# A change to a kernel

A Trainium2 kernel in raw Bass. Each change is traced through the code before it is run; then its result is given, and at the end why.

## The inputs

From the reference program:

~~~python
kernel_name = 'mk_cond_resid_d2_seqx_r2_36115d'
_drawn_inputs = setup_inputs
def setup_inputs(seed: int=0):
    np.random.seed(seed)
    _w = jnp.asarray
    def _rec_inputs():
        import jax
        import jax.numpy as jnp
        _rk = jax.random.key(seed)
        x = -7.109e-05 + 0.9999 * jax.random.normal(jax.random.fold_in(_rk, 1), (32, 128, 1024), jnp.float32)
        _lenS = 128 - jax.random.randint(jax.random.fold_in(_rk, 7), (32,), 0, max(1, 128 // 4) + 1, jnp.int32)
        _lenS2 = 128 - jax.random.randint(jax.random.fold_in(_rk, 8), (32,), 0, max(1, 128 // 4) + 1, jnp.int32)
        itok_B_1_198 = jax.random.randint(jax.random.fold_in(_rk, 11), (32,), 1, 199, jnp.int32)
        cond_1 = jax.random.uniform(jax.random.fold_in(_rk, 12), (32, 1), jnp.float32, 0.0, 1.37214)
        return (x, itok_B_1_198, cond_1)
    x, itok_B_1_198, cond_1 = _rec_inputs()
    def _L0_cond_setup():
        import jax, jax.numpy as jnp
        import numpy as np
        B, C, T = (128, 128, 1024)
        S, D = (200, 128)
        key = jax.random.key(seed)
        k1, k2, k3 = jax.random.split(key, 3)
        x = jax.random.normal(k1, (B, C, T), dtype=jnp.float32)
        conditions = jax.random.randint(k2, (B,), 0, S, dtype=jnp.int64)
        weights = jax.random.normal(k3, (S, C, D), dtype=jnp.float32) / jnp.sqrt(jnp.float32(C))
        return {'x': x, 'conditions': conditions, 'weights': weights}
    _L0_cond_all = _L0_cond_setup()
    _L0_cond_in = {k: v for k, v in _L0_cond_all.items() if k in ('weights',)}
    del _L0_cond_all
    def _L1_cond_setup():
        import jax, jax.numpy as jnp
        import numpy as np
        B, S, D_MODEL, NHEAD = (4, 1024, 1024, 16)
        HEAD_DIM = D_MODEL // NHEAD
        key = jax.random.key(seed)
        ks = jax.random.split(key, 6)
        scale = 1.0 / np.sqrt(D_MODEL)
        return {'hidden_states': jax.random.normal(ks[0], (B, S, D_MODEL), dtype=jnp.float32), 'attention_precision': jax.random.uniform(ks[1], (B, 1, 1), dtype=jnp.float32, minval=0.5, maxval=2.0), 'Wq': jax.random.normal(ks[2], (D_MODEL, D_MODEL), dtype=jnp.float32) * scale, 'Wk': jax.random.normal(ks[3], (D_MODEL, D_MODEL), dtype=jnp.float32) * scale, 'Wv': jax.random.normal(ks[4], (D_MODEL, D_MODEL), dtype=jnp.float32) * scale, 'Wo': jax.random.normal(ks[5], (D_MODEL, D_MODEL), dtype=jnp.float32) * scale}
    _L1_cond_all = _L1_cond_setup()
    _L1_cond_in = {k: v for k, v in _L1_cond_all.items() if k in ('Wq', 'Wk', 'Wv', 'Wo')}
    del _L1_cond_all
    return {'x': x, 'itok_B_1_198': itok_B_1_198, 'cond_1': cond_1, 'L0_cond_weights': _L0_cond_in['weights'], 'L1_cond_Wq': _L1_cond_in['Wq'], 'L1_cond_Wk': _L1_cond_in['Wk'], 'L1_cond_Wv': _L1_cond_in['Wv'], 'L1_cond_Wo': _L1_cond_in['Wo']}
def setup_inputs(seed=0):
    import zlib
    import numpy as np
    out = dict(_drawn_inputs(seed))
    spreads = {}
    factors = {}
    for name, (base, spread) in spreads.items():
        noise = np.random.default_rng([zlib.crc32(name.encode()), seed]).standard_normal(out[name].shape)
        drawn = base * np.exp(spread * noise) if base else spread * noise
        out[name] = jnp.asarray(drawn.astype(out[name].dtype))
    for name, factor in factors.items():
        out[name] = (out[name] * factor).astype(out[name].dtype)
    return out
~~~

## The kernel

This version passes the check below. Parts that the changes do not touch are left out, as marked.

~~~python
from contextlib import ExitStack
import numpy as np
import concourse.bass as bass
from concourse import mybir
B, S, D, H, HD = 32, 128, 1024, 16, 64
GB = 4
NG = B // GB
T = GB * S
DC = D // 128
NC = 4
NW = 200
NEG = -3.0e38
NGRP = 2 * NG
STEPS = 64
PAIR = 28
NP = B // 2
T_SEV = 64
T_ATT = T_SEV + PAIR * (NP - 2)
T_END = T_ATT + NGRP * STEPS
N_OUT = GB * 2
T_PAIR = T_END + N_OUT * DC
NPAIR = (NG - 1) * GB // 2
T_OUT = T_PAIR + NPAIR * PAIR
TICK = 4
T_START = -14
GROUP = (7, 0, 1, 2, 3, 4, 5, 6, 6, 7, 0, 1, 2, 3, 4, 5)
class At:
    def __init__(self):
        self.due = {}
    def put(self, t, item):
        self.due.setdefault(round(t * TICK), []).append(item)
    def __call__(self, tick):
        return self.due.get(tick, ())
def cond_attention(nc, x, idx, cond, w0, wq, wk, wv, wo, mask_d, ident_d, out):
    f32, f32r, i32 = mybir.dt.float32, mybir.dt.float32r, mybir.dt.int32
    ACT, ALU, AX = mybir.ActivationFunctionType, mybir.AluOpType, mybir.AxisListType.X
    pe, act, dve, pool, sp = nc.tensor, nc.scalar, nc.vector, nc.gpsimd, nc.sync
# ... lines 38 to 43 left out
    at_d = nc.dram_tensor("at_scratch", [NG, 128, DC * T], f32).ap()
    woh_d = nc.dram_tensor("woh_scratch", [8, 128, 4 * 512], f32).ap()
    wol_d = nc.dram_tensor("wol_scratch", [8, 128, 4 * 512], f32).ap()
    with ExitStack() as ctx:
# ... lines 48 to 51 left out
        def sem(name):
            return ctx.enter_context(nc.semaphore(name))
# ... lines 54 to 61 left out
        WSH, WSL = [None] * 7, [None] * 7
# ... lines 63 to 95 left out
        with ExitStack() as early:
            BH = sb("BH", [128, 4, 512], f32r, early)
            BL = sb("BL", [128, 4, 512], f32r, early)
# ... lines 99 to 123 left out
        with nc.sbuf_tensor("t_TB", [128, 4, 8, 32], f32) as tile:
            TB = tile
            with nc.sbuf_tensor("t_PT2", [128, GB, 256], f32) as tile:
                PT2 = tile
        WEL = sb("WEL", [128, 4, 512], f32r)
        PT = sb("PT", [128, GB, 256])
        xr = [sb(f"xr{n}", [128, D]) for n in range(2)]
# ... lines 131 to 137 left out
        with nc.sbuf_tensor("t_PS", [128, 8, 2, 128], f32r) as tile:
            PS = tile
# ... lines 140 to 143 left out
        with nc.sbuf_tensor("t_WR", [128, 2, 512], f32) as tile:
            WR = tile
# ... lines 146 to 152 left out
        pe_q, pe_k, pe_v, pe_o = sem("q_block"), sem("k_block"), sem("v_block"), sem("o_block")
        pe_sc, pe_pv = sem("scores"), sem("values")
        pe_a, pe_b = sem("l0_product"), sem("l0_turned")
        act_w, dve_w = sem("w_high"), sem("w_low")
        act_q, dve_q = sem("q_high"), sem("q_low")
        act_k, dve_k = sem("k_high"), sem("k_low")
        act_v, act_vh, pool_vl = sem("v_out"), sem("v_high"), sem("v_low")
        pool_wi, act_wh, pool_wl = sem("l0_w_plus"), sem("l0_w_high"), sem("l0_w_low")
        act_xh, dve_xl, pool_xl, act_x1 = sem("l0_x_high"), sem("l0_x_low_dve"), sem("l0_x_low_pool"), sem("l0_x1")
        act_X, act_XR, dve_X, dve_XR = sem("x_high"), sem("x_raw"), sem("x_low"), sem("x_raw_rest")
        dve_T, act_T, dve_TL, l_T = sem("wv_sum"), sem("wv_sum_high"), sem("wv_sum_low"), [sem(f"load_wv{n}") for n in range(2)]
        pool_Z, act_S, dve_S = sem("x_sum"), sem("x_sum_high"), sem("x_sum_low")
        pe_P, act_r, dve_g = sem("v_product"), sem("v_first_product"), sem("v_gathered")
        act_p, dve_p, s_p = sem("qk_high"), sem("qk_low"), sem("store_qk")
        l_p = [sem(f"load_qk{n}") for n in range(2)]
        l_W = [[sem(f"load_wq_wk{n}_{part}") for part in range(3)] for n in range(4)]
        l_W1 = sem("load_first_columns")
        act_Y, pool_Y = sem("y_high"), sem("y_low")
        dve_s, dve_m, act_e, dve_r = sem("masked"), sem("row_max"), sem("exp"), sem("row_recip")
        pool_n, dve_t = sem("normed"), sem("p_turned")
        act_pt, pool_pt, l_P = sem("pt_high"), sem("pt_low"), sem("load_pt")
        act_c, dve_M, pool_at = sem("at_other_rows"), sem("at_own_rows"), sem("at_out")
        dve_out = sem("out_row")
        dve_ix, dve_beta, pool_z = sem("index"), sem("beta"), sem("zeroed")
        l_ix, l_ident, l_mask, l_cond = sem("load_ix"), sem("load_ident"), sem("load_mask"), sem("load_cond")
        l_x = [sem(f"load_x{n}") for n in range(4)]
        l_w0 = [sem(f"load_w0_{n}") for n in range(4)]
        l_wv = [sem(f"load_wv_chunk{n}") for n in range(12)]
        l_XH = [sem(f"load_xh{n}") for n in range(2)]
        l_XL = [sem(f"load_xl{n}") for n in range(2)]
        l_V = [sem(f"load_v{n}") for n in range(2)]
        l_y = sem("load_y")
        l_x1 = [sem(f"load_x1_{n}") for n in range(4)]
        s_x1 = [sem(f"store_x1_{n}") for n in range(4)]
        s_xt = [sem(f"store_xt{n}") for n in range(2)]
        s_V = [sem(f"store_v{n}") for n in range(4)]
        s_at = [sem(f"store_at{k}") for k in range(2)]
        s_out = [sem(f"store_out{n}") for n in range(4)]
        l_rows = [sem(f"load_wo_rows{n}") for n in range(4)]
        pool_T = sem("wo_sum")
        act_O, dve_O, s_O = sem("wo_high"), sem("wo_low"), sem("store_wo")
# ... lines 194 to 200 left out
        mask_at, exp_at, recip_at, norm_at, turn_at, move_at, half_at, ptl_at, other_at, own_at, at_at = (At() for _ in range(11))
# ... lines 202 to 205 left out
        order, bank_of, before = [], {}, {}
# ... lines 207 to 262 left out
        for p in range(2, NP):
# ... lines 264 to 275 left out
        for p in range(2, NP):
# ... lines 277 to 307 left out
        for j in range(NGRP):
            t0 = T_ATT + STEPS * j
            for c in range(NC):
                n = 4 * j + c
                for i, kind in enumerate("qk"):
                    block(kind, n)
                    for d in range(DC):
                        step_at.put(t0 + 16 * c + 8 * i + d, (kind, n, d))
                done = t0 + 16 * c + 8
                late = 2.5 if n else 0
                q_ev.put(done + late, n)
                ql_ev.put(done + late + 1, n)
                done += 8
                kh_ev.put(done + 0.25, n)
                kl_ev.put(done + 1, n)
                a = done + 5
                for u in range(GB):
                    k = u // 2
# ... lines 326 to 340 stand in the diff
                        pv_at.put(v, 2 * P + z)
                    other_at.put(v + 0.75, P)
                    own_at.put(own, P)
                    at_at.put(own + 1.25, P)
            if j and j != NG:
                for i in range(8):
                    X_load.put(t0 - STEPS + ((25.5, 41.5)[i // 4] if j in (1, NG + 1) else (9.5, 25.5, 41.5)[i // 3]), (j, i))
            for k in range(2):
                V_load.put(t0 + ((-11, 2.75)[k] if j == 0 else -38.5 + 16 * k if j == NG else -6.5), (j, k))
            for u in range(GB):
                v_split.put(t0 + ((17, 19, 27.75, 28.75)[u] if j == 0 else 3.75 + u + 14 * (u // 2)), (j, u))
        t = T_ATT + STEPS * (NG - 1)
        for d, item in ((41.5, (2, 1)), (41.5, (2, 0)), (57.5, (3, 1)), (57.5, (2, 2)), (73.5, (3, 2)), (73.5, (3, 0))):
            W_load.put(t + d, item)
        W1_load = At()
        for n in range(2):
            W1_load.put(t + 9.5 + 16 * n, n)
        for b in range(GB):
            t = T_END + (-70.5, -54.5, -38.5, -22.5)[b]
# ... lines 360 to 364 left out
        for o in range(N_OUT):
            x1_load.put(T_END + ((-4, -4, 8, 10)[o] if o < 4 else 8 * o - 20), o)
# ... lines 367 to 377 left out
        for k, high, low in ((3, -38.5, -54.5), (1, -22.5, -22.5), (0, -6.5, -6.5), (2, 9.5, 9.5),
                             (6, 27, 27), (5, 40, 40), (4, 50, 50), (7, 62, 62)):
            O_fetch.put(T_END + high, (k, 0))
            O_fetch.put(T_END + low, (k, 1))
        yp_load, xp_load, S_add, A_high, A_low, R_at, f_at, c_at, x_at, o_store = (At() for _ in range(10))
        for q in range(NPAIR):
            t = T_PAIR + PAIR * q
            early = t - PAIR
            yp_load.put(T_END + (24, 34)[q] if q < 2 else t - PAIR - 8, q)
# ... lines 387 to 431 left out
        def wv_tile(wi):
            half, d = divmod(wi, DC)
            k, d = divmod(d, 4)
            high, low = ((WSH[(0, 2)[k]], WSL[(0, 2)[k]]) if half == 0 else (BH, BL) if k == 0 else (WSH[6], WSL[6]))
            return high[:, d, :], low[:, d, :]
# ... lines 437 to 439 left out
        T_SLOT = (4, 3, 1, 5)
# ... lines 441 to 464 left out
        def first_columns(tile, n):
            flat = tile[0][:].rearrange("p d t -> p (d t)")
            return flat[:, 1024 * n:1024 * n + 1024].rearrange("p (d e) -> p d e", d=DC)
        def x_at_(j):
            return j % 2 if j < NG else (j + 1) % 2
        OPERAND = (0, 4, 1, 5, 3, 2, 6)
        def batches(q):
            b0 = GB * GROUP[NG + 1 + q // 2] + 2 * (q % 2)
            return b0, b0 + 1
        def operand(q, i):
            if q % 2:
                halves = XH[1][:, i, :], XL[1][:, i, :]
            elif i < 4:
                halves = VH[1][:, i, :], VL[1][:, i, :]
            elif i < 6:
                halves = tuple(t[:, 2 * (i - 4):2 * (i - 4) + 2, :].rearrange("p u s -> p (u s)") for t in (PTH, PTL))
# ... lines 481 to 502 stand in the diff
            return LATE[:, P % 2, 0:256].rearrange("p (u q) -> p u q", u=2)
        def w_sum(i):
            return wo_tile((0, 6, 2, 5, 4, 7, 3)[i])
        def p_bank(q, i):
            which = (0, 1, 0, 1, 2, 1, 2)[i]
            return PJ[which] if q % 2 else (LP, SC[0], SC[1])[which]
        def y_half(q, k):
            if q % 2:
                return Y1[:, 4 * k:4 * k + 4, :].rearrange("p d (b s) -> p d b s", b=2)
            return (PP[:].rearrange("p u h k -> p (u h k)"), PT[:].rearrange("p u k -> p (u k)"))[k].rearrange("p (d b s) -> p d b s", d=4, b=2)
        def sums(i):
            return (WR[:, 0, :], WR[:, 1, :], None, AC[:].rearrange("p k u s -> p (k u s)"))[i].rearrange("p (d s) -> p d s", d=4)
        def raw_operand(q, i):
            if i < 3:
                b, k = ((0, 0), (0, 1), (1, 1))[i]
                return y_half(q, k)[:, :, b, :]
# ... lines 519 to 521 left out
        def x1_half(q, b, half):
            tile = R1[:, b, :] if q % 2 else xr[b][:]
            return tile[:, half * 512:(half + 1) * 512]
        def out_tile(o):
            return LATE[:, o % 4, :] if o % 4 >= 2 else xr[0][:, 512 * (o % 2):512 * (o % 2) + 512]
        def wo_rows(place):
            return xr[place // 2][:, 512 * (place % 2):512 * (place % 2) + 512]
# ... lines 529 to 532 left out
        def wo_half(k, low):
            return wo_tile(k)[low].bitcast(f32).rearrange("p d e -> p (d e)")
        def qk_piece(m):
            if m < 16:
                return PR[m % 2][:], PRH[:], PRL[:]
            return xr[m % 2][:, 0:512], OH[:], OL[:]
        def y_piece(y):
            return xr[0][:].rearrange("p (d s) -> p d s", d=DC)
        def loads_of(j):
            return sum(x_at_(k) == x_at_(j) for k in range(1, j + 1) if k != NG)
        def pe_wait_bank(kind, item):
# ... lines 544 to 549 left out
            elif kind == "k":
                pe.wait_ge(dve_k, 2 * i + 2)
            elif kind == "v":
# ... lines 553 to 555 left out
        def three(bank, lh, ll, rh, rl, first, last, goes_on=False):
            pe.matmul(bank, lh, rh, start=first, stop=False, skip_group_check=goes_on)
            pe.matmul(bank, lh, rl, start=False, stop=False, skip_group_check=goes_on)
            return pe.matmul(bank, ll, rh, start=False, stop=last, skip_group_check=goes_on)
# ... lines 560 to 571 left out
        def pe_step(kind, item, d):
# ... lines 573 to 577 left out
            if d == 0:
                pe_wait_bank(kind, item)
                if item == 0 and kind == "q":
                    pe.wait_ge(act_v, 2 * GB + NP - 3)
                    pe.wait_ge(dve_g, 5 * (NP - 3))
                if j == 0 and c < 3:
                    pe.wait_ge(l_W[n][c], 32)
                elif j == NG and c == 0:
                    pe.wait_ge(l_W1, 64)
                elif j == NG and c < 3:
                    pe.wait_ge(l_W[2 + n][c], 32)
                elif j == NG + 1 and c == 0:
# ... lines 590 to 601 left out
            elif d == DC - 1:
                mm.then_inc(pe_k, 1)
        def pe_v_wait(p, i):
# ... lines 605 to 611 left out
            elif i == 1:
                if k < 2:
                    pe.wait_ge(act_v, 8)
                else:
                    pe.wait_ge(dve_g, 5 * (k - 2) + 5)
            elif i == 2:
                pe.wait_ge(act_r, k + 1)
            elif i in (3, 5, 6):
                pe.wait_ge(dve_g, 5 * k + {3: 1, 5: 2, 6: 3}[i])
# ... lines 621 to 624 left out
                pe_v_wait(p, i)
            lh, ll = v_operand(p, i)
            mm = three(v_bank(p, i)[:], lh[:, d], ll[:, d], WSH[i][:, d, :], WSL[i][:, d, :], i in (0, 1, 4) and d == 0, d == 3, i in (2, 3, 5, 6))
            if d == 3:
                mm.then_inc(pe_P, 1)
        def pe_scores(U):
            n, u = divmod(U, GB)
            cols = slice(u * 128, (u + 1) * 128)
            if u == 0:
                pe.wait_ge(dve_k, 2 * n + 2)
            if U == 0:
                pe.wait_ge(act_v, 2 * GB + NP - 2)
                pe.wait_ge(dve_g, 5 * (NP - 2))
            z = u // 2
            three(SC[z][:, 256 * (u % 2):256 * (u % 2) + 256], QH[:, cols], QL[:, cols], KH[:, u, :], KL[:, u, :], True, True).then_inc(pe_sc, 1)
        def pe_values(U):
            n, u, z = U // GB, U % GB, U % 2
# ... lines 642 to 648 stand in the diff
                    pe.wait_ge(dve_M, 2 * P)
            for h in range(2):
                moving = PS[:, 2 * u + h].rearrange("p a q -> p (a q)")
                mm = pe.matmul(PV2[:, z, 256 * h:256 * h + 256], VV[j % 2][:, u, 2 * c + h, :], moving, start=True, stop=True)
            mm.then_inc(pe_pv, 1)
        def pe_l0_a(bb, h):
            bank = l0_bank(bb, h)
            if bb < GB:
                pe.wait_ge(pool_wl, bb + 1)
                pe.wait_ge(dve_xl, 2 * bb + h + 1)
                if l0_bank_before(bb, h):
                    pe.wait_ge(dve_X, l0_bank_before(bb, h))
            else:
                if h == 0:
                    pe.wait_ge(pool_wl, bb + 1)
                pe.wait_ge(pool_xl, 2 * (bb - GB) + h + 1)
                pe.wait_ge(dve_X, l0_bank_before(bb, h))
# ... lines 666 to 677 left out
        def pe_out_step(tick):
            if tick < T_END * TICK or tick >= T_PAIR * TICK or tick % TICK:
                return
            o, d = divmod(tick // TICK - T_END, DC)
# ... lines 682 to 694 left out
        def pe_product(q, i):
# ... lines 696 to 704 left out
            elif q >= 2:
                pe.wait_ge(dve_c, 6 * (q - 2) + 6)
            elif q == 1:
# ... lines 708 to 713 left out
        def pe_zeros(n):
            pe.wait_ge(pool_z, 1)
            for _ in range(n):
                pe.matmul(PJ[2][:], PRL[:, 0:128], PRL[:], start=True, stop=True)
        def pe_program():
            pe_zeros(18)
            for tick in range(T_START * TICK, (T_OUT + 4) * TICK):
# ... lines 721 to 739 left out
        def act_x_halves(bb, h):
# ... lines 741 to 743 left out
            act.activation(xh[h][:], x_tile(bb)[:, h * 512:(h + 1) * 512], ACT.Copy).then_inc(act_xh, 1)
        def act_X_half(bb, h):
# ... lines 746 to 750 left out
            elif p > 3:
# ... lines 752 to 754 left out
            act.activation(x_place(XHP, bb, slice(h * 4, h * 4 + 4)), four(l0_bank(bb, h)[:]), ACT.Copy).then_inc(act_X, 1)
# ... lines 756 to 759 left out
            elif p > 2 and b == 0:
                act.wait_ge(pool_Z, 4 * (k - 1) + 3)
            elif p > 2:
                act.wait_ge(dve_S, 4 * (k - 1) + 2)
            act.activation(raw_x(p, b, 0), four(l0_bank(bb, 0)[:]), ACT.Copy).then_inc(act_XR, 1)
        def act_sum_high(p, i):
# ... lines 766 to 771 left out
            act.activation(four(SH[:, s, :]), x_sum(s), ACT.Copy).then_inc(act_S, 1)
        def act_v_out(n):
# ... lines 774 to 782 left out
            act.activation(v_slot(n), bank[:], ACT.Copy).then_inc(act_v, 1)
        def act_load_wo(k, low):
            act.wait_ge(pe_k, 64)
            act.dma_start(wo_half(k, low), (woh_d, wol_d)[low][k]).then_inc(l_O[k], 16)
        def act_program():
            for tick in range(T_START * TICK, (T_OUT + 4) * TICK):
                for bb in l0_wh(tick):
# ... lines 790 to 792 left out
                    act.activation(wh[:], wr[bb % 4][:], ACT.Copy).then_inc(act_wh, 1)
                for bb, h in l0_xh(tick):
                    act_x_halves(bb, h)
                for bb, h in l0_x1(tick):
                    act.wait_ge(pe_a, 2 * bb + h + 1)
                    act.activation(x_tile(bb)[:, h * 512:(h + 1) * 512], l0_bank(bb, h)[:], ACT.Copy).then_inc(act_x1, 1)
                for p in r_at(tick):
                    k = p - 2
                    act.wait_ge(pe_P, 7 * k + 1)
                    if k:
                        act.wait_ge(dve_g, 5 * k - 1)
                    else:
                        act.wait_ge(dve_TL, 16)
                    act.activation(GA[:, 0, :], v_bank(p, 0)[:], ACT.Copy).then_inc(act_r, 1)
# ... lines 807 to 812 left out
                for j, u in v_split(tick):
                    act.wait_ge(l_V[u // 2], 16 * (j + 1))
                    if j < 2:
                        act.wait_ge(pe_P, 7 * (NP - 2))
                    else:
                        act.wait_ge(pe_pv, 16 * (j - 1))
                    act.activation(v_high(VV[j % 2], u), by_heads(VX[:, u, :]), ACT.Copy).then_inc(act_vh, 1)
                for wi in w_high(tick):
                    act.wait_ge(l_wv[wv_load(wi)], 16 if wi < DC else 32)
                    act.activation(wv_tile(wi)[0], W0[wi // 8][:, wi % 8, :], ACT.Copy).then_inc(act_w, 1)
                for c, i in T_high(tick):
                    act.wait_ge(dve_T, 4 * c + i + 1)
                    act.wait_ge(dve_w, 16)
                    act.activation(WSH[T_SLOT[i]][:, c, :], raw_wv(c)[T_PLACE[i]], ACT.Copy).then_inc(act_T, 1)
                for m in p_split(tick):
                    raw, high, low = qk_piece(m)
# ... lines 829 to 831 left out
                    act.activation(high, raw, ACT.Copy).then_inc(act_p, 1)
                for n in kh_ev(tick):
# ... lines 834 to 836 left out
                    else:
                        act.wait_ge(pool_z, 3)
                    pj = PJ[bank_of["k", n]][:].rearrange("p (b s) -> p b s", b=GB)
                    for h in range(2):
                        r = slice(64 * h, 64 * h + 64)
                        act.activation(KH[r, :, 128 * h:128 * h + 128], pj[r], ACT.Copy).then_inc(act_k, 1)
                for n in q_ev(tick):
                    act.wait_ge(pe_q, n + 1)
                    if n:
                        act.wait_ge(pe_sc, 4 * n)
                    else:
                        for z in range(3):
                            act.wait_ge(s_x1[z], 16 * x1_stores(z))
                    act.activation(QH[:], PJ[bank_of["q", n]][:], ACT.Copy).then_inc(act_q, 1)
                for U in exp_at(tick):
                    u = U % GB
                    act.wait_ge(dve_m, U + 1)
                    for h in range(2):
                        act.activation(PP[:, u, h, :], PP[:, u, h, :], ACT.Exp, bias=st[:, 0, u, h:h + 1],
                                       scale=1.0, accum_out=st[:, 1, u, h:h + 1]).then_inc(act_e, 1)
# ... lines 857 to 868 stand in the diff
                    if P >= 2:
                        act.wait_ge(pool_at, P - 1)
                    act.activation(AC[0:64, k], PV2[64:128, :, 0:128], ACT.Copy).then_inc(act_c, 1)
                    act.activation(AC[64:128, k], PV2[0:64, :, 256:384], ACT.Copy).then_inc(act_c, 1)
                for y in y_high(tick):
                    act.wait_ge(l_y, 16 * (y + 1))
                    act.wait_ge(pe_k, 4 * (NGRP - 1))
                    act.activation(XH[1][:, :, y * 128:(y + 1) * 128], y_piece(y), ACT.Copy).then_inc(act_Y, 1)
                for c, k in O_split(tick):
                    m = 8 * c + k
                    if k < 4:
                        act.wait_ge(l_rows[O_PLACE[k]], 16 * (c + 1))
                    else:
                        act.wait_ge(pool_T, 4 * c + k - 3)
                    if m:
                        act.wait_ge(s_O, 32 * m)
                    else:
                        act.wait_ge(s_p, 32 * 32)
                    act.activation(OH[:], wo_rows(O_PLACE[k]), ACT.Copy).then_inc(act_O, 1)
                for q, i in A_high(tick):
# ... lines 889 to 893 left out
                        act.wait_ge(pe_R, 7 * (q - 1))
                    elif q == 1:
                        act.wait_ge(pe_o, N_OUT)
                    else:
                        act.wait_ge(pe_pv, 4 * 64)
                    act.activation(operand(q, i)[0], raw_operand(q, i), ACT.Copy).then_inc(act_A, 1)
                for q in f_at(tick):
                    act.wait_ge(pe_R, 7 * q + 1)
                    if q:
                        act.wait_ge(dve_c, 6 * (q - 1) + 3)
                        act.wait_ge(pool_x, 3 * q)
                    else:
                        act.wait_ge(s_at[0], 16 * 64)
                    act.activation(LATE[:, 0, :], p_bank(q, 0)[:], ACT.Copy).then_inc(act_f, 1)
        def dve_turn(P):
            n, k = divmod(P, 2)
# ... lines 910 to 921 stand in the diff
            chunks = slice(h * 4, h * 4 + 4)
            bank = four(l0_bank(bb, h)[:])
            if p >= 2 and h == 0:
                dve.wait_ge(act_XR, bb - GB + 1)
            else:
                dve.wait_ge(act_X, 2 * bb + h + 1)
            dve.tensor_tensor(x_place(XLP, bb, chunks), bank, x_place(XHP, bb, chunks).bitcast(f32), ALU.subtract).then_inc(dve_X, 1)
            if p < 2 or h == 0:
                return
            if p > 2 and b == 0:
                dve.wait_ge(pool_Z, 4 * (k - 1) + 4)
            elif p > 2:
                dve.wait_ge(pool_Z, 4 * (k - 1) + 1)
            dve.tensor_copy(raw_x(p, b, 1), bank).then_inc(dve_XR, 1)
        def dve_gather(p, i):
            k = p - 2
            dve.wait_ge(pe_P, 7 * k + (2, 4, 5, 6, 7)[i])
            bank = v_bank(p, (1, 3, 4, 5, 6)[i])[:]
            if i == 0:
                dve.wait_ge(act_r, k + 1)
                if k:
                    dve.wait_ge(dve_g, 5 * k)
                dve.tensor_tensor(GA[:, 1, :], bank, GA[:, 0, :], ALU.add).then_inc(dve_g, 1)
            elif i == 1:
                dve.tensor_tensor(GA[:, 2, :], bank, GA[:, 0, :], ALU.add).then_inc(dve_g, 1)
            else:
                n = 2 * GB + 4 * k + i - 1
                if i == 2:
                    dve.wait_ge(dve_g, 5 * k + 2)
                dve.wait_ge(s_V[n % 4], 16 * (n // 4))
                dve.tensor_tensor(v_slot(n), bank, GA[:, (2, 0, 1)[i - 2], :], ALU.add).then_inc(dve_g, 1)
        def dve_program():
# ... lines 954 to 959 left out
            for tick in range(T_START * TICK, (T_OUT + 4) * TICK):
                if tick == 8 * TICK:
                    dve.wait_ge(l_cond, 16)
                    dve.tensor_scalar(beta[:], beta[:], 4.0, HD ** -0.5, ALU.min, ALU.mult).then_inc(dve_beta, 1)
                for bb, h in l0_xl(tick):
# ... lines 965 to 967 left out
                    dve.tensor_tensor(xl[h][:], x_tile(bb)[:, h * 512:(h + 1) * 512], xh[h][:].bitcast(f32), ALU.subtract).then_inc(dve_xl, 1)
# ... lines 969 to 972 left out
                for p, i in S_low(tick):
                    s = S_ORDER[i]
                    dve.wait_ge(act_S, 4 * (p - 2) + i + 1)
                    dve.tensor_tensor(four(SL[:, s, :]), x_sum(s), four(SH[:, s, :]).bitcast(f32), ALU.subtract).then_inc(dve_S, 1)
                for wi in w_low(tick):
                    high, low = wv_tile(wi)
                    dve.wait_ge(act_w, wi + 1)
                    dve.tensor_tensor(low, W0[wi // 8][:, wi % 8, :], high.bitcast(f32), ALU.subtract).then_inc(dve_w, 1)
                for c, i in T_add(tick):
# ... lines 982 to 987 left out
                    dve.tensor_tensor(raw[T_PLACE[i]], raw[left], raw[right], ALU.subtract).then_inc(dve_T, 1)
                for c, i in T_low(tick):
                    dve.wait_ge(act_T, 4 * c + i + 1)
                    high, low = WSH[T_SLOT[i]][:, c, :], WSL[T_SLOT[i]][:, c, :]
                    dve.tensor_tensor(low, raw_wv(c)[T_PLACE[i]], high.bitcast(f32), ALU.subtract).then_inc(dve_TL, 1)
                for m in p_split(tick - TICK):
                    raw, high, low = qk_piece(m)
                    dve.wait_ge(act_p, m + 1)
                    dve.tensor_tensor(low, raw, high.bitcast(f32), ALU.subtract).then_inc(dve_p, 1)
                for n in kl_ev(tick):
                    pj = PJ[bank_of["k", n]][:].rearrange("p (b s) -> p b s", b=GB)
                    for h in range(2):
                        r, k = slice(64 * h, 64 * h + 64), slice(128 * h, 128 * h + 128)
                        dve.wait_ge(act_k, 2 * n + h + 1)
                        dve.tensor_tensor(KL[r, :, k], pj[r], KH[r, :, k].bitcast(f32), ALU.subtract).then_inc(dve_k, 1)
                for n in ql_ev(tick):
                    dve.wait_ge(act_q, n + 1)
                    dve.tensor_tensor(QL[:], PJ[bank_of["q", n]][:], QH[:].bitcast(f32), ALU.subtract).then_inc(dve_q, 1)
                for U in mask_at(tick):
                    n, u = divmod(U, GB)
                    bb = GROUP[n // NC] * GB + u
                    if n and u == 0:
                        dve.wait_ge(dve_t, 2 * n)
# ... lines 1011 to 1027 left out
                for P in own_at(tick):
# ... lines 1029 to 1032 left out
                    elif P >= 2:
# ... lines 1034 to 1038 left out
                for c, k in O_split(tick - TICK):
                    m = 8 * c + k
                    dve.wait_ge(act_O, m + 1)
                    if m:
                        dve.wait_ge(dve_O, m)
                    dve.tensor_tensor(OL[:], wo_rows(O_PLACE[k]), OH[:].bitcast(f32), ALU.subtract).then_inc(dve_O, 1)
                for q, i in A_low(tick):
                    dve.wait_ge(act_A, 7 * q + i + 1)
                    ah, al = operand(q, i)
                    dve.tensor_tensor(al, raw_operand(q, i), ah.bitcast(f32), ALU.subtract).then_inc(dve_A, 1)
                for q, i in c_at(tick):
# ... lines 1050 to 1058 left out
                    elif i == 2:
# ... lines 1060 to 1069 left out
                if T_END * TICK <= tick < T_PAIR * TICK and tick % (DC * TICK) == DC * TICK - 1:
                    o = (tick - T_END * TICK) // (DC * TICK)
# ... lines 1072 to 1074 left out
        def pool_x_sum(p, i):
# ... lines 1076 to 1085 left out
            elif i == 1:
                pool.wait_ge(pool_Z, 4 * k + 1)
                pool.tensor_tensor(x_sum(1), x_sum(0), a11, ALU.subtract).then_inc(pool_Z, 1)
            elif i == 2:
                pool.wait_ge(pool_Z, 4 * k + 2)
                pool.tensor_tensor(x_sum(2), a11, a21, ALU.subtract).then_inc(pool_Z, 1)
            else:
                if k:
                    pool.wait_ge(dve_S, 4 * (k - 1) + 4)
                pool.tensor_tensor(x_sum(3), a12, x_sum(1), ALU.subtract).then_inc(pool_Z, 1)
        def pool_program():
            pool.memset(PRL[:].bitcast(f32), 0.0).then_inc(pool_z, 1)
            for tick in range(T_START * TICK, (T_OUT + 4) * TICK):
                if tick == (T_ATT - 20) * TICK:
                    pool.wait_ge(pe_b, 64)
                    pool.wait_ge(s_p, 32 * 16)
                    for z in range(3):
                        pool.wait_ge(s_x1[z], 16 * x1_stores(z))
                    pool.memset(KH[:].bitcast(f32), 0.0).then_inc(pool_z, 1)
# ... lines 1105 to 1116 stand in the diff
                        pool.wait_ge(l_ident, 16)
                    pool.tensor_tensor(wr[bb % 4][:], wr[bb % 4][:], ident[:], ALU.add).then_inc(pool_wi, 1)
                for bb in l0_wl(tick):
                    pool.wait_ge(act_wh, bb + 1)
                    pool.tensor_tensor(wl[:], wr[bb % 4][:], wh[:].bitcast(f32), ALU.subtract).then_inc(pool_wl, 1)
                for bb, h in l0_xl(tick):
                    if bb < GB:
                        continue
                    pool.wait_ge(act_xh, 2 * bb + h + 1)
                    pool.tensor_tensor(xl[h][:], x_tile(bb)[:, h * 512:(h + 1) * 512], xh[h][:].bitcast(f32), ALU.subtract).then_inc(pool_xl, 1)
                for p, i in Z_add(tick):
                    pool_x_sum(p, i)
                for j, u in v_split(tick):
                    pool.wait_ge(act_vh, GB * j + u + 1)
                    pool.tensor_tensor(v_low(VV[j % 2], u), by_heads(VX[:, u, :]), v_high(VV[j % 2], u).bitcast(f32), ALU.subtract).then_inc(pool_vl, 1)
                for P in norm_at(tick):
                    u = 2 * (P % 2)
                    pool.wait_ge(dve_r, P + 1)
# ... lines 1135 to 1143 stand in the diff
                for y in y_low(tick):
                    cols = slice(y * 128, (y + 1) * 128)
                    pool.wait_ge(act_Y, y + 1)
                    pool.tensor_tensor(XL[1][:, :, cols], y_piece(y), XH[1][:, :, cols].bitcast(f32), ALU.subtract).then_inc(pool_Y, 1)
                for c, k in O_add(tick):
                    left, right = ((1, 0), (3, 1), (3, 0), (2, 3))[k - 4]
                    pool.wait_ge(dve_O, 8 * c + 4)
                    if k > 4:
                        pool.wait_ge(pool_T, 4 * c + k - 4)
                    pool.tensor_tensor(wo_rows(O_PLACE[k]), wo_rows(left), wo_rows(right), ALU.subtract).then_inc(pool_T, 1)
                for q, i in S_add(tick):
                    (a11, a21), (a12, a22) = ([y_half(q, k)[:, :, b, :] for b in range(2)] for k in range(2))
                    if i == 0:
                        pool.wait_ge(l_yp[q % 2], 32 * (q // 2 + 1))
                        if q:
# ... lines 1159 to 1165 stand in the diff
                        pool.tensor_tensor(sums(1), sums(0), a11, ALU.subtract).then_inc(pool_S, 1)
                    elif i == 2:
                        pool.wait_ge(pool_S, 4 * q + 2)
                        pool.tensor_tensor(a21, a11, a21, ALU.subtract).then_inc(pool_S, 1)
                    else:
                        if q == 0:
                            pool.wait_ge(pool_at, 2 * 64)
                        pool.tensor_tensor(sums(3), a12, sums(1), ALU.subtract).then_inc(pool_S, 1)
                for q, i in x_at(tick):
                    b, half = ((1, 0), (0, 1), (1, 1))[i]
                    if i == 0:
                        pool.wait_ge(act_f, q + 1)
                        pool.wait_ge(l_xp[q % 2], 32 * (q // 2 + 1))
                    else:
                        pool.wait_ge(dve_c, 6 * q + (1, 3)[i - 1])
                    pool.tensor_tensor(x1_half(q, b, half), x1_half(q, b, half), LATE[:, i, :], ALU.add).then_inc(pool_x, 1)
        def sp_load_x(bb):
# ... lines 1183 to 1204 left out
        def sp_store_X(p):
            g, b = divmod(p, 2)
            sp.wait_ge(dve_X, 4 * p + 4)
            for tile, to in ((XHP, xth_d), (XLP, xtl_d)):
                src = tile[0][:, b].bitcast(f32).rearrange("p d t -> p (d t)")
                sp.dma_start(to[g][:, 2048 * b:2048 * b + 2048], src).then_inc(s_xt[b], 16)
        def sp_store_v(n):
# ... lines 1212 to 1216 left out
            elif i == 0:
                sp.wait_ge(act_v, 2 * GB + k + 1)
            else:
                sp.wait_ge(dve_g, 5 * k + i + 2)
            sp.dma_start(v_d[half][g][:, b * 512:(b + 1) * 512], v_slot(n)).then_inc(s_V[n % 4], 16)
        def sp_load_qk(m):
# ... lines 1223 to 1226 left out
            elif m == 16:
                for n in range(4):
                    sp.wait_ge(s_V[n], 16 * 16)
            elif m not in (1, 17):
                sp.wait_ge(dve_p, m - 1)
            sp.dma_start(qk_piece(m)[0], (wq, wk)[which][d * 128:(d + 1) * 128, half * 512:(half + 1) * 512]).then_inc(l_p[m % 2], 16)
        def sp_store_qk(m):
            raw, high, low = qk_piece(m)
# ... lines 1235 to 1238 left out
            sp.dma_start(to[1], low.bitcast(f32).rearrange("p (c e) -> p c e", c=NC)).then_inc(s_p, 16)
        def qk_half(n, low, cells):
            return (wh_d, wl_d)[low][n][:, 1024 * cells.start:1024 * cells.stop]
        def sp_load_W(n, part):
            cells = (slice(0, 1), slice(1, 2), slice(2, 4))[part]
            for low in range(2):
                if n == 0 and low == 0 and part == 0:
                    sp.wait_ge(s_p, 32 * 16)
                if n < 2 and part == 0:
                    sp.wait_ge(pe_P, 7 * (NP - 3) + 2 * n + low + 1)
                if n >= 2 and low == 0:
                    sp.wait_ge((pe_q, pe_k)[n - 2], 4 * NG - (3, 2, 0)[part])
                to = w_columns((WH, WL)[low][n % 2])[:, cells].bitcast(f32).rearrange("p c d e -> p (c d e)")
                sp.dma_start(to, qk_half(n, low, cells)).then_inc(l_W[n][part], 16)
        def sp_load_W1(n):
# ... lines 1254 to 1256 left out
            for low in range(2):
                to = first_columns((XH, XL)[low], n).bitcast(f32).rearrange("p d e -> p (d e)")
                sp.dma_start(to, qk_half(2 + n, low, slice(0, 1))).then_inc(l_W1, 16)
        def sp_load_X(j, i):
            z, g = x_at_(j), GROUP[j]
            if i == 0 and j == 1:
                sp.wait_ge(pe_P, 7 * (NP - 2))
                for n in range(2):
                    sp.wait_ge(s_xt[n], 32 * NG)
            elif i == 0 and j == NG + 1:
                sp.wait_ge(pe_k, 4 * NG + 1)
            elif i == 0:
                sp.wait_ge(pe_k, 4 * (j - 1))
            low, cols = i % 2, slice(1024 * (i // 2), 1024 * (i // 2) + 1024)
            to = (XH, XL)[low][z][:].bitcast(f32).rearrange("p d t -> p (d t)")[:, cols]
            sp.dma_start(to, (xth_d, xtl_d)[low][g][:, cols]).then_inc((l_XH, l_XL)[low][z], 16)
        def sp_load_V(j, k):
            if j == 0:
                sp.wait_ge(dve_S, 4 * (NP - 2))
# ... lines 1276 to 1278 left out
                sp.wait_ge(pool_vl, GB * j)
            cols = slice(1024 * k, 1024 * k + 1024)
            sp.dma_start(VX[:, 2 * k:2 * k + 2, :].rearrange("p u e -> p (u e)"), v_d[j // NG][GROUP[j]][:, cols]).then_inc(l_V[k], 16)
        def sp_load_x1(o):
            b, half = turns[o]
            if o < 4:
                sp.wait_ge(pool_Y, GB)
                for z in range(3):
                    sp.wait_ge(s_x1[z], 16 * x1_stores(z))
                if o >= 2:
                    sp.wait_ge(pe_sc, GB * 64)
            else:
                sp.wait_ge(s_out[o % 4], 16)
            sp.dma_start(out_tile(o), x1_d[GROUP[NG] * GB + b][:, half * 512:(half + 1) * 512]).then_inc(l_x1[o % 4], 16)
        def sp_wait_at(rounds):
            for k in range(2):
# ... lines 1295 to 1310 stand in the diff
                sp_wait_at(NG + 1)
            else:
                sp.wait_ge(pool_Y, y)
            src = at_d[GROUP[NG]].rearrange("p (d t) -> p d t", d=DC)[:, :, y * 128:(y + 1) * 128]
            sp.dma_start(y_piece(y), src).then_inc(l_y, 16)
        def sp_load_wo_rows(c, place):
            if c == 0 and place == 0:
                sp.wait_ge(dve_p, 32)
            elif c:
                sp.wait_ge(dve_O, 8 * (c - 1) + (5, 6, 8, 7)[place])
                if place in (0, 3):
                    sp.wait_ge(pool_T, 4 * (c - 1) + (3 if place == 0 else 4))
            r0, c0 = 512 * (place // 2) + 128 * c, 512 * (place % 2)
            sp.dma_start(wo_rows(place), wo[r0:r0 + 128, c0:c0 + 512]).then_inc(l_rows[place], 16)
        def sp_store_wo(c, k):
            m, cols = 8 * c + k, slice(c * 512, (c + 1) * 512)
            sp.wait_ge(act_O, m + 1)
            sp.dma_start(woh_d[k][:, cols], OH[:].bitcast(f32)).then_inc(s_O, 16)
            sp.wait_ge(dve_O, m + 1)
            sp.dma_start(wol_d[k][:, cols], OL[:].bitcast(f32)).then_inc(s_O, 16)
# ... lines 1331 to 1337 stand in the diff
                sp.wait_ge(pe_pv, 16 * (NGRP - 1))
            elif k in (0, 2):
                sp.wait_ge(pe_q, 64)
            sp.dma_start(wo_half(k, low), (woh_d, wol_d)[low][k]).then_inc(l_O[k], 16)
# ... lines 1342 to 1348 stand in the diff
                sp.wait_ge(dve_A, 7 * (q - 1))
            done = NG + 2 + q // 2
            sp_wait_at(done)
            src = at_d[g].rearrange("p (d t) -> p d t", d=DC)
            for k in range(2):
                to = y_half(q, k).rearrange("p d b s -> p d (b s)")
                sp.dma_start(to, src[:, 4 * k:4 * k + 4, b * 128:b * 128 + 256]).then_inc(l_yp[q % 2], 16)
        def sp_load_pair_x1(q):
            if q == 0:
                for n in range(4):
                    sp.wait_ge(s_out[n], 16 * 2)
            elif q == 1:
                sp.wait_ge(pe_o, GB)
            else:
                sp.wait_ge(s_op[q % 2], 64 * (q // 2))
            for k, bb in enumerate(batches(q)):
                tile = R1[:, k, :] if q % 2 else xr[k][:]
                sp.dma_start(tile, x1_d[bb]).then_inc(l_xp[q % 2], 16)
        def sp_program():
# ... lines 1368 to 1385 left out
            for tick in range(T_START * TICK, (T_OUT + 4) * TICK):
# ... lines 1387 to 1405 left out
                for m in p_split(tick - TICK):
# ... lines 1407 to 1415 left out
                for n in move_at(tick):
# ... lines 1417 to 1427 left out
                for c, k in O_split(tick - TICK):
                    sp_store_wo(c, k)
                for k, low in O_fetch(tick):
                    if k < 4:
                        sp_load_wo(k, low)
# ... lines 1433 to 1442 left out
                if T_END * TICK <= tick < T_PAIR * TICK and tick % (DC * TICK) == DC * TICK - 1:
                    o = (tick - T_END * TICK) // (DC * TICK)
# ... lines 1445 to 1481 left out
~~~

## The check

Each version is built for the chip and then run in the instruction-level simulator with its race detector on. The run must end, and the outputs must be finite and agree with the reference within bounds. A version can fail by a data race, a semaphore race, a deadlock, NaN or inf, wrong values, a read of memory that it has not written, or a refusal by the build. The simulator fills memory that was never written with NaN and refuses most reads of bytes that still belong to an earlier tile. The race detector takes semaphore waits and drains, with what follows from them, as order. Queue order serves between TensorE's matmuls and transposes, except in the row-tile case below; on another engine it does not order a compute instruction's write after an earlier compute instruction's read, whatever the distance. It also counts as data races, when nothing orders them, two engines on one PSUM bank and 32-partition quadrant, reads included; two matmuls from different row tiles of one tiling mode into one bank and quadrant; and two Pool instructions in which different Q7 cores both read or both write the same 16 partitions, the cores being counted from each operand's start partition. A wait on an engine's compute instruction covers its earlier compute instructions. Most reads of SBUF or PSUM bytes last written under another tensor's name are refused, padding included.

## Change 1, to the kernel above

~~~diff
--- before.py
+++ after.py
@@ -326,15 +326,16 @@
                     sc_at.put(a + k, GB * n + u)
                     mask_at.put(a + 1 + 2 * k, GB * n + u)
                     exp_at.put(a + (2, 3, 4, 5)[u], GB * n + u)
-                move_at.put(a + 10, n)
+                move_at.put(a + 10.5, n)
                 for k in range(2):
                     P = 2 * n + k
                     recip_at.put(a + 4 + 2 * k, P)
                     norm_at.put(a + 4.25 + 2 * k, P)
                     turn_at.put(a + 7.5 + 1.5 * k, P)
                     last = n == 4 * NGRP - 1
-                    half_at.put(a + (20 if last else 25.25) + 0.5 * k, P)
-                    ptl_at.put(a + (20.75 if last else 26) + 1.5 * k, P)
+                    if k == 0:
+                        half_at.put(a + (18 if last else 22.25), n)
+                        ptl_at.put(a + (18.75 if last else 23.25), n)
                     v = a + (27.25 + 3.25 * k if last else 29 + 4.5 * k)
                     own = v + (1.75 if n >= 4 * NGRP - 2 else (1.75, 8.5)[k])
                     for z in range(2):
@@ -481,22 +482,22 @@
             else:
                 halves = QH[:], QL[:]
             return tuple(four(h) for h in halves)
-        def turned(n):
-            return TB[:] if n < 58 else WR[:].rearrange("p a (b c) -> p (a b) c", b=2).rearrange("p j (u q) -> p j u q", u=8)
         def p_tile(n):
-            return PT if n % 2 == 0 else PT2 if n < 58 else xr[1][:].rearrange("p (i q) -> p i q", i=4)
+            if n < 58:
+                return TB[:] if n % 2 == 0 else PT2[:].rearrange("p j (u q) -> p j u q", u=8)
+            if n % 2 == 0:
+                return PT[:].rearrange("p j (u q) -> p j u q", u=8)
+            return WR[:].rearrange("p a (b c) -> p (a b) c", b=2).rearrange("p j (u q) -> p j u q", u=8)
         def v_high(tile, u):
             return tile[:, u].rearrange("p (a b) (c e) -> p a (b c) e", b=2, c=2)[:, :, 0:4:3, :]
         def v_low(tile, u):
             return tile[:, u].rearrange("p (a b) (c e) -> p a (b c) e", b=2, c=2)[:, :, 1:3, :]
         def by_heads(rows):
             return rows.rearrange("p (a b e) -> p a b e", a=4, b=2)
-        def p_half(P, low):
-            u = 4 * (P % 2)
-            return PS[:, u:u + 4, low, :].rearrange("p u (i q) -> p u i q", i=4)
-        def p_raw(P):
-            u = 4 * (P % 2)
-            return p_tile(P // 2)[:].rearrange("p i (u q) -> p u i q", u=8)[:, u:u + 4]
+        def p_half(i, low):
+            return PS[0:32 * i + 32, :, low, 32 * i:32 * i + 32]
+        def p_raw(n, i):
+            return p_tile(n)[0:32 * i + 32, i]
         def at_tile(P):
             if P < 2 * (4 * NGRP - 1):
                 return AT[:, P % 2]
@@ -642,7 +643,7 @@
             j, c = divmod(n, NC)
             P = U // 2
             if z == 0:
-                pe.wait_ge(pool_pt, P + 1)
+                pe.wait_ge(pool_pt, 4 * n + 4)
                 if c == 0:
                     pe.wait_ge(pool_vl, GB * j + u + 2)
                 if P:
@@ -857,12 +858,15 @@
                 for k, low in O_fetch(tick):
                     if k >= 4:
                         act_load_wo(k, low)
-                for P in half_at(tick):
-                    n = P // 2
-                    act.wait_ge(l_P, 160 * (n + 1))
+                for n in half_at(tick):
+                    act.wait_ge(l_P, 96 * (n + 1))
+                    act.wait_ge(dve_t, 2 * n + 2)
                     if n:
                         act.wait_ge(pe_pv, 4 * n)
-                    act.activation(p_half(P, 0), p_raw(P), ACT.Copy).then_inc(act_pt, 1)
+                    else:
+                        act.wait_ge(pool_z, 4)
+                    for i in range(4):
+                        act.activation(p_half(i, 0), p_raw(n, i), ACT.Copy).then_inc(act_pt, 1)
                 for P in other_at(tick):
                     k = P % 2
                     act.wait_ge(pe_pv, 2 * P + 2)
@@ -910,12 +914,10 @@
             dve.wait_ge(pool_n, P + 1)
             if n == 0:
                 dve.wait_ge(dve_g, 5 * (NP - 2))
-            elif n == 58:
-                dve.wait_ge(s_O, 32 * 32)
-            elif k == 0:
-                dve.wait_ge(l_P, 160 * n)
+            elif n >= 2 and k == 0:
+                dve.wait_ge(pool_pt, 4 * (n - 1))
             pp = PP[:, 2 * k:2 * k + 2].rearrange("p u h (j c) -> p j (u h) c", j=4)
-            dve.transpose(turned(n)[:, :, 4 * k:4 * k + 4, :], pp).then_inc(dve_t, 1)
+            dve.transpose(p_tile(n)[:, :, 4 * k:4 * k + 4, :], pp).then_inc(dve_t, 1)
         def dve_X_half(bb, h):
             p, b = divmod(bb, 2)
             k = p - 2
@@ -1105,12 +1107,7 @@
                     pool.memset(KL[:].bitcast(f32), 0.0).then_inc(pool_z, 1)
                 if tick == (T_ATT - 8) * TICK:
                     pool.wait_ge(dve_S, 4 * (NP - 2))
-                    pool.memset(PT[:], 0.0).then_inc(pool_z, 1)
-                    pool.wait_ge(dve_g, 5 * (NP - 2))
-                    pool.memset(PT2[:], 0.0).then_inc(pool_z, 1)
-                if tick == (T_END - 76) * TICK:
-                    pool.wait_ge(dve_O, 32)
-                    pool.memset(xr[1][:], 0.0).then_inc(pool_z, 1)
+                    pool.memset(PS[:].bitcast(f32), 0.0).then_inc(pool_z, 1)
                 for bb in l0_wi(tick):
                     pool.wait_ge(l_w0[bb % 4], 16 * (bb // 4 + 1))
                     if bb == 0:
@@ -1135,9 +1132,10 @@
                     pp = PP[:, u:u + 2].rearrange("p u h k -> p (u h) k")
                     r = st[:, 2, u:u + 2, :].rearrange("p u h -> p (u h)").unsqueeze(2).to_broadcast([128, 4, 128])
                     pool.tensor_tensor(pp, pp, r, ALU.mult).then_inc(pool_n, 1)
-                for P in ptl_at(tick):
-                    pool.wait_ge(act_pt, P + 1)
-                    pool.tensor_tensor(p_half(P, 1), p_raw(P), p_half(P, 0).bitcast(f32), ALU.subtract).then_inc(pool_pt, 1)
+                for n in ptl_at(tick):
+                    for i in range(4):
+                        pool.wait_ge(act_pt, 4 * n + i + 1)
+                        pool.tensor_tensor(p_half(i, 1), p_raw(n, i), p_half(i, 0).bitcast(f32), ALU.subtract).then_inc(pool_pt, 1)
                 for P in at_at(tick):
                     pool.wait_ge(dve_M, 2 * P + 2)
                     pool.tensor_tensor(at_tile(P), at_tile(P), AC[:, P % 2], ALU.add).then_inc(pool_at, 1)
@@ -1159,7 +1157,7 @@
                             pool.wait_ge(dve_A, 7 * q)
                         else:
                             pool.wait_ge(s_O, 32 * 32)
-                            pool.wait_ge(l_P, 160 * 64)
+                            pool.wait_ge(pool_pt, 4 * 64)
                         pool.tensor_tensor(sums(0), a21, a22, ALU.add).then_inc(pool_S, 1)
                     elif i == 1:
                         pool.wait_ge(pool_S, 4 * q + 1)
@@ -1295,16 +1293,10 @@
                 sp.wait_ge(s_at[k], 16 * NC * rounds)
         def sp_move_p(n):
             sp.wait_ge(dve_t, 2 * n + 2)
-            if n == 0:
-                sp.wait_ge(pool_z, 5)
-            elif n >= 2:
-                sp.wait_ge(pool_pt, 2 * n - 2)
-            if n == 59:
-                sp.wait_ge(pool_z, 6)
+            tile = p_tile(n).rearrange("p j u q -> p j (u q)")
             for i in range(4):
-                for j in range(i + 1):
-                    src = turned(n)[32 * i:32 * i + 32, j].rearrange("a u q -> a (u q)")
-                    sp.dma_start(p_tile(n)[32 * j:32 * j + 32, i, :], src).then_inc(l_P, 16)
+                for j in range(i):
+                    sp.dma_start(tile[32 * j:32 * j + 32, i], tile[32 * i:32 * i + 32, j]).then_inc(l_P, 16)
         def sp_load_y(y):
             if y == 0:
                 sp.wait_ge(dve_O, 32)
@@ -1331,7 +1323,7 @@
         def sp_load_wo(k, low):
             if k == 3 and low:
                 sp.wait_ge(s_O, 32 * 32)
-                sp.wait_ge(pool_pt, 2 * 58)
+                sp.wait_ge(pool_pt, 4 * 58)
             elif k == 3:
                 sp.wait_ge(pool_vl, GB * NGRP)
             if k == 1:
@@ -1342,7 +1334,7 @@
         def sp_load_pair(q):
             g, b = divmod(batches(q)[0], GB)
             if q == 0:
-                sp.wait_ge(pool_pt, 2 * 64)
+                sp.wait_ge(pool_pt, 4 * 64)
             elif q == 1:
                 sp.wait_ge(pe_o, GB)
             else:
~~~

### Trace

1. The diff, in order.
 - Schedule: the move of n goes to a+10.5. `half_at` and `ptl_at` become one entry per n, at a+22.25 and a+23.25 (last n: 18 and 18.75).
 - `turned` is removed. `p_tile(n)` becomes TB (even) or PT2 (odd) for n<58, and PT (even) or WR (odd) from 58.
 - `p_half` and `p_raw` now take a query block i, on partitions 0 to 32i+31.
 - PE values wait `pool_pt` 4n+4.
 - ACT: `l_P` 96(n+1), `dve_t` 2n+2, `pe_pv` 4n or `pool_z` 4; four copies into PS.
 - DVE turn: the `s_O` wait at n=58 and the `l_P, 160 * n` wait are removed; `pool_pt` 4(n-1) is added for n>=2.
 - Pool: the memsets of PT, PT2 and xr[1] go; one memset of PS comes. Low halves run per i, and the S_add wait becomes `pool_pt` 256.
 - SP: the move is in place inside one tile, with j<i only, and loses its `pool_z` and `pool_pt` waits. The WO and pair loads get rescaled `pool_pt` counts.

2. Shapes. TB is [128,4,8,32], and PT2 as [128,4,256] splits to the same. WR [128,2,512] gives 2·2 rows of 256, split to 8×32. `p_raw(n, i)` is [32i+32, 8, 32]; `p_half(i, low)` is `PS[0:32i+32, :, low, 32i:32i+32]`, also [32i+32, 8, 32]. All operands start at partition 0, so the quadrants and Q7 cores match. These forms are legal.

3. Does the in-place move overwrite its own sources? A source is (row block i, column j) and a destination is (row block j, column i), with j<i. Sources lie strictly below the diagonal and destinations strictly above. The sets are disjoint and the diagonal stays where the transpose left it. For i=3 the copy reads row blocks 0, 1, 2 (moved) and 3 (diagonal). The data mapping is right.

4. Are the unwritten PS rows defined? For i=0, rows 32..127 of columns 0..31 are never copied. The Pool line `pool.memset(PS[:].bitcast(f32), 0.0).then_inc(pool_z, 1)` fills them. The `pool_z` count is PRL 1, KH 2, KL 3, PS 4, which is what ACT awaits at n=0. What PS overlays before that is left out, so the sufficiency of `dve_S` alone is undecided.

5. Counts. A move has 0+1+2+3 = 6 DMAs, 96 increments. After n=0 the total is 96, after n=1 it is 192, after n=63 it is 6144; the wait `96 * (n + 1)` matches. `pool_pt` gains 4 per n: PE at n=0 needs 4, at n=63 needs 256. WEL's low half loads after 4·58 = 232, which covers n=0..57, the last users of TB and PT2. These close.

6. Slot reuse. Turn n=2 writes TB after `pool_pt` 4, so Pool has read all of tile 0, and its `act_pt` waits imply that ACT has too. Turn 1 writes PT2, a different tile. The tile's readers are covered.

7. Which increments can meet ACT's wait `l_P >= 96` for n=0? Move 0 follows `dve_t` 2 and gives 96. Move 1 follows `sp.wait_ge(dve_t, 2 * n + 2)`, i.e. 4, and adds to the same `l_P`. The old turn held `dve.wait_ge(l_P, 160 * n)` for k==0, so turn 1 could not start until move 0 had landed. That line is gone, and its replacement does not run for n=1.

8. Might another chain hold move 1 behind move 0 or behind ACT's wait? With T_ATT as zero, n=0 has a=21: move 0 at 31.5, half 0 at 43.25, ptl 0 at 44.25, values from 50. For n=1, a=37: exp at 39..42, norms at 41.25 and 43.25, turns at 44.5 and 46, move at 47.5. Turn 1 needs `pool_n` 3 and 4. Pool puts the norms before ptl 0, and ACT puts the n=1 exps before half 0. So neither norm depends on `l_P` 96. As far as printed: Mask n=1 waits only `dve_t` 2. Move 0 and move 1 can therefore be in flight together, with only the SP queue between them.

9. Does the queue help? The Trainium skill, in its DMA page, states that completion is not FIFO per issuing engine, and that two DMAs in flight sharing one semaphore can fill a wait with the later one's early increments. So `l_P >= 96` can be met by, say, 90 increments of move 0 and 6 of move 1. ACT would then copy TB rows that have not landed. This is a wait that different increments can meet.

10. A middle trip, n=30. Turn 31 waits `pool_pt` 120, which shows n=29 complete and thus `l_P` 2880 reached. Move 30's 96 increments and move 31's 96 are again both open while ACT waits for 2976. SP's work between the two moves, where it concerns at-stores, follows values of n=29, not half 30. The new `pool_pt` wait bounds the overlap at two moves; it does not remove it. The extra ACT wait on `dve_t` 2n+2 orders only the diagonals.

11. The removed wait at n=58. `dve.wait_ge(s_O, 32 * 32)` stood before the first WR write. WR is now first written at n=59, with `pool_pt` 232 and `pool_n` only. Pool's later S_add still awaits `s_O` 1024 before writing sums in WR, which suggests that WR shares bytes with OH and OL. The allocation lines are left out, so a late data race there is likely but not shown. PT at n=58 has no such clue.

12. Deadlock. ACT at half n waits `pe_pv` 4n: the last values of n-1 are placed at a+17.5, before a+22.25 (and before a+18 for the last n). PE's wait 4n+4 follows ptl at a+23.25, ahead of a+29. No cycle appears.

13. Ranking. The shared `l_P` is exposed from the first two trips, on every schedule as far as ordering goes; it comes well before any WR conflict at n=59. ACT's read against move 0's write is left unordered by the same cause, so a data-race report is the nearest alternative. The forecast is a semaphore race on `l_P`.

Verdict before the run: it fails with a semaphore race (chance of passing: 6 in 100).

### Result

The version failed with a semaphore race.

~~~text
SemaphoreRace: SP (I-1041) increments semaphore 167:load_pt from 96 to 112 and is not ordered after Activation (I-9257)'s wait for it >= 96, which can be met by SP (I-1029) (incremented it to 16), SP (I-1030) (incremented it to 32), SP (I-1031) (incremented it to 48), SP (I-1032) (incremented it to 64), SP (I-1033) (incremented it to 80), SP (I-1034) (incremented it to 96) and also by SP (I-1030) (incremented it to 32), SP (I-1031) (incremented it to 48), SP (I-1032) (incremented it to 64), SP (I-1033) (incremented it to 80), SP (I-1034) (incremented it to 96) and this update: on hardware the wait may pass after either.
~~~

## Trying a fix

Steps 7 to 9 found it: I-1041 is move 1's first DMA, able to replace I-1029 in I-9257's count of 96. `act_pt` must hold each move. Two other dropped waits likely matter: `s_O` before WR at n=59, `dve_g` before PS's memset.

~~~diff
--- before.py
+++ after.py
@@ -917,4 +917,6 @@
             elif n >= 2 and k == 0:
                 dve.wait_ge(pool_pt, 4 * (n - 1))
+            if n == 59 and k == 0:
+                dve.wait_ge(s_O, 32 * 32)
             pp = PP[:, 2 * k:2 * k + 2].rearrange("p u h (j c) -> p j (u h) c", j=4)
             dve.transpose(p_tile(n)[:, :, 4 * k:4 * k + 4, :], pp).then_inc(dve_t, 1)
@@ -1108,4 +1110,5 @@
                 if tick == (T_ATT - 8) * TICK:
                     pool.wait_ge(dve_S, 4 * (NP - 2))
+                    pool.wait_ge(dve_g, 5 * (NP - 2))
                     pool.memset(PS[:].bitcast(f32), 0.0).then_inc(pool_z, 1)
                 for bb in l0_wi(tick):
@@ -1293,4 +1296,6 @@
                 sp.wait_ge(s_at[k], 16 * NC * rounds)
         def sp_move_p(n):
+            if n:
+                sp.wait_ge(act_pt, 4 * n)
             sp.wait_ge(dve_t, 2 * n + 2)
             tile = p_tile(n).rearrange("p j u q -> p j (u q)")
~~~

Four high copies per n put `act_pt` at 4n before move n, so its increments follow ACT's earlier wait. Half n is placed at a+22.25 and move n+1 at a+26.5, so no cycle is expected. The other two waits return at places no earlier than the original ones. No semaphore or space is added. What PS, PT and WR overlay is partly left out, so a hidden data race is the main risk. Chance of passing: 80 in 100.

The patched version passed the check.

The run confirms that ordering move n+1 behind ACT's wait for move n cures the race; nothing was run on a chip. It adds more order than needed: one finished copy would do, and the overlap of successive moves is lost. "`act_pt` must hold each move" is false: `if n:` exempts move 0, and one semaphore per tile parity at `then_inc(l_P, 16)` and ACT's wait would do. The `s_O` and `dve_g` waits are guesses at left-out lines.

## Why change 1 failed

The rule is in the message and in the Trainium skill's DMA page: two in-flight DMAs on one semaphore can satisfy a wait early, with stale reads observed on trn2. A chip could thus feed ACT unmoved rows; not run. An increment that the wait did not count is safe when it is ordered after the wait, or after the increments that the wait counted. In the starting kernel `dve.wait_ge(l_P, 160 * n)` held turn 1, and so move 1, behind the increments that ACT's first wait counted. The new `pool_pt` wait starts only at n=2, and even there it holds move n behind ACT's wait for move n-2, not behind the one for move n-1.

The trace in hindsight. Steps 7 to 9 decided it.

Step 6 is false for the failing version: "The tile's readers are covered" forgets that move 0's DMAs also read TB. `pool_pt` 4 rests on ACT's `l_P` wait, which can pass with one of them outstanding. Step 10 fails in the same way: `pool_pt` 120 does not show that move 29 landed, since move 30's increments can help to reach 2880, so that wait does not bound the overlap at two moves there. In the patched version both waits do show it.

Step 8's "Mask n=1 waits only `dve_t` 2" rests on left-out lines, and so does step 5's reading that the k=3 low load fills WEL, since `wo_tile` is not printed. That WEL takes the bytes of TB and PT2 fits the printed allocation: both leave their `with` blocks just before WEL is allocated, and their 4 KiB each per partition make up its 8 KiB.

Step 4's doubt about PS and step 11's about WR stay open: the patched version has both waits back, so its pass does not show whether `dve_S` alone would do for PS, or whether WR needs `s_O` at n=59.

To carry over. When a change removes a wait that kept one DMA group from starting before the previous group landed, check whether both groups increment the same semaphore, and whether each later increment on it is ordered after the earlier wait or after the increments which that wait counted.
